# A change to a kernel

A Trainium2 kernel in raw Bass. Each change is traced through the code before it is run; then its result is given, and at the end why.

## The inputs

From the reference program:

~~~python
kernel_name = 'mk_gps_d2_gnn_r32_a1f4c3'
~~~

The reference program's inputs, by name, type and shape:

~~~text
x: float32 [3125, 256]
src: int32 [53125]
dst: int32 [53125]
L0_gnn_eps_down: float32 []
L0_gnn_W1_down: float32 [256, 64]
L0_gnn_lng_down: float32 [64]
L0_gnn_lnb_down: float32 [64]
L0_gnn_W2_down: float32 [64, 256]
L0_gnn_eps_up: float32 []
L0_gnn_W1_up: float32 [256, 64]
L0_gnn_lng_up: float32 [64]
L0_gnn_lnb_up: float32 [64]
L0_gnn_W2_up: float32 [64, 256]
L0_gnn_ln1_g: float32 [256]
L0_gnn_ln1_b: float32 [256]
L0_gnn_ln2_g: float32 [256]
L0_gnn_ln2_b: float32 [256]
L0_gnn_dir_emb: float32 [2, 256]
L0_mix_Wqkv: float32 [768, 256]
L0_mix_ln1_g: float32 [256]
L0_mix_ln1_b: float32 [256]
L0_mix_W1: float32 [256, 256]
L0_mix_b1: float32 [256]
L0_mix_W2: float32 [256, 256]
L0_mix_b2: float32 [256]
L0_mix_ln2_g: float32 [256]
L0_mix_ln2_b: float32 [256]
L0_ffn_gamma: float32 [256]
L0_ffn_beta: float32 [256]
L0_ffn_Wr: float32 [256, 8]
L0_ffn_br: float32 [8]
L0_ffn_W1: float32 [8, 256, 512]
L0_ffn_b1: float32 [8, 512]
L0_ffn_W2: float32 [8, 512, 256]
L0_ffn_b2: float32 [8, 256]
L1_gnn_W1: float32 [256, 256]
L1_gnn_b1: float32 [256]
L1_gnn_W2: float32 [256, 256]
L1_gnn_att_src: float32 [256]
L1_gnn_att_dst: float32 [256]
L1_gnn_b2: float32 [256]
L1_mix_Wq: float32 [256, 256]
L1_mix_Wkv: float32 [512, 256]
L1_mix_Wproj: float32 [256, 256]
L1_mix_bproj: float32 [256]
L1_ffn_gate_w: float32 [256, 16]
L1_ffn_gate_b: float32 [16]
L1_ffn_w1: float32 [16, 256, 512]
L1_ffn_w2: float32 [16, 256, 512]
L1_ffn_w3: float32 [16, 512, 256]
~~~

## The kernel

This version passes the check below. Parts that the changes do not touch are left out, as marked.

~~~python
from contextlib import ExitStack
import concourse.bass as bass
from concourse import mybir
F32 = mybir.dt.float32
F32R = mybir.dt.float32r
BF16 = mybir.dt.bfloat16
F16 = mybir.dt.float16
I32 = mybir.dt.int32
ALU = mybir.AluOpType
ACT = mybir.ActivationFunctionType
AX = mybir.AxisListType
NODES = 3125
EDGES = 53125
C = 256
KC = C // 128
ROWS = 125
TILES = NODES // ROWS
GROUP = 5
# ... lines 19 to 25 left out
WINS = NODES // WIN
WPT = ROWS // WIN
CH = 128
CHUNKS = -(-EDGES // CH)
CHUNKS_PAD = CHUNKS + 4
FIXED = 4
MORE_MAX = CHUNKS
CHUNK_ROWS = 512
DMA_ROWS = 112
# ... lines 35 to 41 stand in the diff
def rows_dma(eng, out, in_, sem):
    eng.dma_start(out[0:DMA_ROWS], in_[0:DMA_ROWS]).then_inc(sem, 16)
    eng.dma_start(out[DMA_ROWS:ROWS], in_[DMA_ROWS:ROWS]).then_inc(sem, 16)
class Banks:
    def __init__(self, nc):
# ... lines 47 to 49 left out
        self.sems = [[nc.alloc_semaphore(f"signal{n}", num=n) for n in bank] for bank in BANKS]
        for bank in BANKS:
            nc.gpsimd.sem_clear(bank)
        self.arm(nc.gpsimd, 2)
        nc.all_engine_barrier()
    def arm(self, eng, count):
        self.armed = count
        eng.sem_clear(BANKS[self.stage % 2])
        for sem in self.sems[self.stage % 2][:count]:
            eng.sem_inc(sem, START)
class Memory:
# ... lines 61 to 64 left out
    def sb(self, name, shape, dt=F32):
        return self.stack.enter_context(self.nc.sbuf_tensor(f"{self.stage}_{name}", list(shape), dt))
    def ps(self, name, shape=(128, 512), dt=F32):
        return self.stack.enter_context(self.nc.psum_tensor(f"{self.stage}_{name}", list(shape), dt))
    def sem(self, name):
        assert name not in self.signals
        self.signals[name] = self.unused.pop(0)
        return self.signals[name]
# ... lines 73 to 91 left out
        last = nc.vector.scalar_tensor_tensor(out(u), out(u), rstd[:, u:u + 1], shift, ALU.mult, ALU.add)
# ... lines 93 to 111 left out
def copy_transposed(nc, dst, banks, fn=ACT.Copy, bias=None):
# ... lines 113 to 115 left out
        last = nc.scalar.activation(dst[:, k, 4 * ROWS:GROWS], banks[2][:, k * ROWS:(k + 1) * ROWS], fn, **more)
# ... lines 117 to 126 left out
def two_by_two(eng, count, body):
    with eng.Fori(0, count // 2) as i:
        body(i * 2, 0, i)
        body(i * 2 + 1, 1, i)
    body(count - 1, 0, count // 2)
def overlapped(eng, count, early, late):
    for step in early:
# ... lines 134 to 146 left out
        block = m.block()
# ... lines 148 to 163 left out
    tiles = slice(g * GROUP, (g + 1) * GROUP)
# ... lines 165 to 167 left out
def front(nc, K, stage, w_y, y_width, w_kv, w_q, y_scale, x_from=None, x_landed=None, next_sems=0):
    with ExitStack() as st:
# ... lines 170 to 181 left out
        ps_t = [m.ps(f"ps_t{i}") for i in range(3)]
        ps_y = [m.ps(f"ps_y{i}") for i in range(2)]
        ps_kv = [m.ps(f"ps_kv{i}") for i in range(2)]
        acc = m.ps("acc")
# ... lines 186 to 188 left out
        t_done, xt_ready, y_done, y_used, kv_done, kv_read, kv_exp, key_ready, key_used = (
            m.sem(n) for n in ("t_done", "xt_ready", "y_done", "y_used", "kv_done", "kv_read", "kv_exp",
                               "key_ready", "key_used"))
# ... lines 192 to 196 left out
        block = m.block()
        @block.sync
        def _(sp):
            def rows(g):
# ... lines 201 to 297 left out
            def add(g, b):
                tiles = bass.ds(g * GROUP, GROUP)
                pool.wait_ge(x_in[b], (g - b) * 32 + 64 + START)
                nc.gpsimd.tensor_tensor(K.X[:, tiles, :], K.X[:, tiles, :], K.XN[:, tiles, :], ALU.add).then_inc(x_added, 1)
                pool.wait_ge(x_added, g * 2 - 1 + START)
                nc.gpsimd.tensor_tensor(K.X[:, tiles, :], K.X[:, tiles, :], K.Y[:, tiles, :], ALU.add).then_inc(x_added, 1)
# ... lines 304 to 388 left out
        def sb(name, shape):
            return stack.enter_context(nc.sbuf_tensor("md_" + name, list(shape), F32))
# ... lines 391 to 397 left out
        self.wide = sb("wide", (ROWS, 4, C))
# ... lines 399 to 415 left out
def mix_and_down(nc, K, D):
    W, N = K.md, (TILES + 1) // 2
    WIDE = 2 * ROWS
    with ExitStack() as st:
# ... lines 420 to 434 left out
        var, neg, rstd, shift = ([m.sb(f"{n}{i}", (ROWS, 4, 2)) for i in range(4)]
                                 for n in ("var", "neg", "rstd", "shift"))
        ps_a, ps_m, ps_h, ps_o = m.ps("ps_a", (128, 1024)), m.ps("ps_m"), m.ps("ps_h"), m.ps("ps_o")
# ... lines 438 to 448 left out
        block = m.block()
# ... lines 450 to 455 left out
        def _(sp):
            for i in range(4):
                rows_dma(sp, K.adj_in[i], K.adj_t[i:i + 1].rearrange("t p n -> (t p) n"), first_in[i])
            for i in range(4):
                sp.wait_ge(first_in[i], 32 + START)
        @block.vector
        def _(dve):
# ... lines 463 to 477 left out
            def shifts(s, which):
                n = tiles(s)[1]
                dve.wait_ge(rstd_ready[which], s + 1 + START)
                v.tensor_tensor(shift[which][:, s % 4, 0:n], neg[which][:, s % 4, 0:n], rstd[which][:, s % 4, 0:n],
                                ALU.mult).then_inc(shift_ready[which], 1)
# ... lines 483 to 516 left out
            def rows(s):
                n = tiles(s)[1]
                dve.wait_ge(w_done, s + 1 + START)
                dve.wait_ge(base_done, s + 1 + START)
                if s >= 3:
                    dve.wait_ge(zr_done, s - 2 + START)
                v.tensor_tensor(row[s % 3][:, 0:n, :], ps_w[0:ROWS, 0:n * C].rearrange("p (u c) -> p u c", c=C),
                                base[s % 2][:, 0:n, :], ALU.add).then_inc(row_done, 1)
# ... lines 525 to 568 left out
        def _(act):
            def normalise(s, dst, src, which, done):
                act.wait_ge(shift_ready[which], s + 1 + START)
                for u in range(tiles(s)[1]):
                    last = nc.scalar.activation(dst[:, u, :], src[:, u, :], ACT.Identity,
                                                bias=shift[which][:, s % 4, u:u + 1],
# ... lines 575 to 616 left out
            def rows(s):
                if s >= 3:
                    act.wait_ge(g_done, s - 2 + START)
                    act.wait_ge(x1_done, s - 2 + START)
                normalise(s, zr[s % 3], row[s % 3], ROW, zr_done)
# ... lines 622 to 759 left out
            def rows(s):
                pe.wait_ge(hid_t_done, s + 1 + START)
                if s >= 1:
                    pe.wait_ge(row_done, s + START)
                for u in range(tiles(s)[1]):
                    last = nc.tensor.matmul(ps_w[0:ROWS, u * C:(u + 1) * C], hid_t[s % 2][:, u * ROWS:(u + 1) * ROWS],
                                            W.wg[:], start=True, stop=True)
                last.then_inc(w_done, 1)
# ... lines 768 to 804 left out
        low_all = m.sb("low", (CH, CHUNKS + FIXED + MORE_MAX))
        key_all = m.sb("key", (CH, CHUNKS + FIXED + MORE_MAX))
        low = low_all[:, 0:CHUNKS_PAD]
# ... lines 808 to 828 left out
        adj = [m.sb(f"tile{i}", (ROWS, TILES, ROWS), BF16) for i in range(2)]
        adj_t = [m.sb(f"tile_t{i}", (ROWS, NODES), BF16) for i in range(2)]
        ps_w = [[m.ps(f"ps_w{i}{j}") for j in range(2)] for i in range(2)]
        ps_t = [m.ps(f"ps_t{i}", (128, 1024), BF16) for i in range(3)]
# ... lines 833 to 843 left out
        keyed, one_ready, win_done, win_read, t_done, t_read, stored, t_stored, tile_used = (
            m.sem(n) for n in ("keyed", "one_ready", "win_done", "win_read", "t_done", "t_read",
                               "stored", "t_stored", "tile_used"))
        block = m.block()
# ... lines 848 to 860 left out
            def landed(t):
                sp.wait_ge(stored, t * 32 + 32 + START)
                sp.nop().then_inc(tile_used, 1)
# ... lines 864 to 866 left out
            def step(t, b):
                store_turned(t - 1, 1 - b)
                landed(t - 1)
                store(t, b)
                turned_landed(t - 1)
# ... lines 872 to 1037 left out
            def add(banks, ones, keys, start, stop):
                for bank, (a, z) in enumerate(SPLIT):
                    last = nc.tensor.matmul(banks[bank][0:ROWS, 0:z - a], ones, keys[:, a:z],
                                            start=start, stop=stop)
                return last
# ... lines 1043 to 1089 left out
def load_tiles(sp, buffers, source, arrived, used, loaded=False):
# ... lines 1091 to 1111 left out
        def sb(name, shape):
            return stack.enter_context(nc.sbuf_tensor("gu_" + name, list(shape), F32))
        self.D = D
        self.w2, self.eps1 = sb("w2", (64, C)), sb("eps1", (ROWS, 1))
        self.thin, self.wide = sb("thin", (64, 2)), sb("wide", (ROWS, 2, C))
# ... lines 1117 to 1128 left out
def gin_up(nc, K):
    cuts = [(a, min(a + 500, NODES)) for a in range(0, NODES, 500)]
    W = K.gu
    with ExitStack() as st:
        m = Memory(nc, st, "up", K.banks)
        adj_t = K.adj_in
        agg_t = m.sb("agg_t", (128, NODES))
        ps = [m.ps(f"ps{i}") for i in range(7)]
        arrived = [m.sem(f"in{i}") for i in range(4)]
        used, summed, moved, turned, w_in = (m.sem(n) for n in ("used", "summed", "moved", "turned", "w_in"))
        block = m.block()
        @block.gpsimd
        def _(pool):
            K.banks.arm(pool, SETTLE_SEMS)
        @block.sync
        def _(sp):
            W.load(sp, w_in)
            load_tiles(sp, adj_t, K.adj_t, arrived, used, loaded=True)
            sp.wait_ge(w_in, W.LOADS * 16 + START)
# ... lines 1148 to 1169 left out
        def _(act):
            for i, (a, z) in enumerate(cuts):
                act.wait_ge(summed, i + 1 + START)
                nc.scalar.activation(agg_t[:, a:z], ps[i][:, 0:z - a], ACT.Copy).then_inc(moved, 1)
# ... lines 1174 to 1194 left out
        self.layer = layer
# ... lines 1196 to 1208 left out
        wide = KC * self.hidden
# ... lines 1210 to 1218 left out
class Slots:
    def __init__(self, nc, m, K, X, banks, hots):
        self.nc, self.K, self.X = nc, K, X
        E, S = X.n, X.slot_tiles
# ... lines 1223 to 1226 left out
        self.keep, self.total, self.run = (m.sb(n, (ROWS, E, TILES)) for n in ("keep", "total", "run"))
# ... lines 1228 to 1233 left out
        self.part_i, self.part = m.sb("part_i", (ROWS, 2, TILES * 2), I32), m.sb("part", (ROWS, 2, TILES * 2))
        self.node = m.sb("node", (ROWS, TILES, 2))
        self.spare = m.sb("spare", (128, 1))
        self.place_f = m.sb("place_f", (128, 4, S))
        self.hot, self.low_hot, self.high_hot = hots
        self.ps_p, self.ps_s, self.ps_r = banks
# ... lines 1240 to 1242 left out
        nc, X, L0 = self.nc, self.X, self.X.layer == 0
# ... lines 1244 to 1253 left out
    def count(self, pe):
        nc, K, X = self.nc, self.K, self.X
        E, S = X.n, X.slot_tiles
# ... lines 1257 to 1272 left out
        nc, K, X, L0 = self.nc, self.K, self.X, self.X.layer == 0
        v, E = nc.vector, X.n
        pick, gate, both, keep, total, run = self.pick, self.gate, self.both, self.keep, self.total, self.run
# ... lines 1276 to 1278 left out
        part_i, part, node, spare, place_f = self.part_i, self.part, self.node, self.spare, self.place_f
        hot, low_hot, high_hot = self.hot, self.low_hot, self.high_hot
        ps_p, ps_s, ps_r = self.ps_p, self.ps_s, self.ps_r
# ... lines 1282 to 1363 left out
        at, empty, to, from_ = (place_f[:, i, :] for i in range(4))
# ... lines 1365 to 1381 left out
def settle(nc, K, D, X):
    W, E, N = K.gu, X.n, (TILES + 1) // 2
# ... lines 1384 to 1386 left out
        wr, bias = m.sb("wr", (128, KC, E)), m.sb("bias", (ROWS, E))
# ... lines 1388 to 1394 left out
        var, neg, rstd, shift = (m.sb(n, (ROWS, 4, 3, 2)) for n in ("var", "neg", "rstd", "shift"))
        half, factor, offset = (m.sb(n, (ROWS, 3, 2)) for n in ("half", "factor", "offset"))
        logit = m.sb("logit", (ROWS, TILES, E))
        top, top_at = m.sb("top", (ROWS, TILES, 8)), m.sb("top_at", (ROWS, TILES, 8), mybir.dt.uint32)
# ... lines 1399 to 1401 left out
        ps_w, ps_t = ([m.ps(f"{n}{i}") for i in range(2)] for n in ("ps_w", "ps_t"))
        counts, found = m.ps("counts"), m.ps("found")
# ... lines 1404 to 1416 left out
        zh_done, turned, hid_t_done, w_done, w_used, zr_done, scaled, added, z_done, t_done, xt_done, l_done, l_used = (
            m.sem(n) for n in ("zh_done", "turned", "hid_t_done", "w_done", "w_used", "zr_done", "scaled", "added",
                               "z_done", "t_done", "xt_done", "l_done", "l_used"))
        gap_ready, grown_ready, half_made = m.sem("gap_ready"), m.sem("grown_ready"), m.sem("half_made")
        mv_ready, rooted, shift_ready = (m.sem(n) for n in ("mv_ready", "rooted", "shift_ready"))
        block = m.block()
# ... lines 1423 to 1552 left out
            def rows(s, step):
                if s >= 3:
                    act.wait_ge(added, s - 2 + START)
                normalise(s, step, zr[s % 3], lambda u: row[s % 3][:, u, :], ROW, zr_done)
# ... lines 1557 to 1602 left out
            def add(s):
                t, n = tiles(s)
                pool.wait_ge(scaled, s + 1 + START)
                p.tensor_tensor(K.X[:, t:t + n, :], K.X[:, t:t + n, :], zr[s % 3][:, 0:n, :], ALU.add).then_inc(added, 1)
# ... lines 1607 to 1672 left out
def route(nc, K, D, X, sums):
    E = X.n
    with ExitStack() as st:
        m = Memory(nc, st, "route1", K.banks)
        wr = m.sb("wr", (128, KC, E))
        bias = m.sb("bias", (ROWS, E))
# ... lines 1679 to 1683 left out
        top, top_at = m.sb("top", (ROWS, GROUP, 8)), m.sb("top_at", (ROWS, GROUP, 8), mybir.dt.uint32)
        at_f = m.sb("at_f", (ROWS, GROUP, 8))
        gap, grown, denom = (m.sb(n, (ROWS, GROUP)) for n in ("gap", "grown", "denom"))
        ps_t = [m.ps(f"ps_t{i}") for i in range(3)]
# ... lines 1688 to 1690 left out
        w_in, var_ready, std_ready, row_ready, saved, t_done, xt_ready, l_done, l_used, gap_ready, grown_ready = (
# ... lines 1692 to 1695 left out
        block = m.block()
# ... lines 1697 to 1720 left out
        def _(pool):
            slots.number(pool)
            K.banks.arm(pool, EXPERTS_SEMS)
# ... lines 1724 to 1810 left out
def experts(nc, K, D, X, sums, next_sems, landed_x=None):
    L0, H = X.layer == 0, X.hidden
    HB = H // 128
    with ExitStack() as st:
        m = Memory(nc, st, f"experts{X.layer}", K.banks)
        rows = [m.sb(f"rows{i}", (128, C)) for i in range(8)]
# ... lines 1817 to 1822 left out
        ps_t = [m.ps(f"ps_t{i}") for i in range(2)]
        ps_h = [[m.ps(f"ps_h{n}_{i}") for n in range(len(X.ups))] for i in range(2)]
        ps_o = [m.ps(f"ps_o{i}") for i in range(2)]
        rows_in, scattered = X.rows_in, X.scattered
        weights_in = [m.sem(f"weights_in{i}") for i in range(2)]
        turned, xt_ready, h_done, h_ready, hid_ready, o_done, o_used, out_ready, out_free = (
            m.sem(n) for n in ("turned", "xt_ready", "h_done", "h_ready", "hid_ready", "o_done", "o_used", "out_ready",
                               "out_free"))
        landed, up_copied, down_copied = (m.sem(n) for n in ("landed", "up_copied", "down_copied"))
        tick = m.sem("tick")
        block = m.block(no_gpsimd_drain=True)
# ... lines 1834 to 1916 left out
            def step(t, r, i):
                if is_tile(t + 1, X):
                    up(t + 1, r + 1)
                if is_tile(t + 2, X):
                    turn(t + 2, r + 2, i)
                down(t, r)
            in_steps(pe, X.slot_tiles, first, step)
        @block.scalar
        def _(act):
            def move(t, r):
                if not L0:
                    act.wait_ge(turned, t + 1 + START)
                    nc.scalar.activation(xt[r % 2][:].rearrange("p k s -> p (k s)"), ps_t[r % 2][:, 0:C],
                                         ACT.Copy).then_inc(xt_ready, 1)
# ... lines 1931 to 1959 left out
            def step(t, r, i):
                if is_tile(t + 2, X):
                    move(t + 2, r + 2)
                if is_tile(t + 1, X):
                    activate(t + 1, r + 1)
                if is_tile(t + 2, X):
                    copy_down(t + 2, r + 2)
            in_steps(act, X.slot_tiles, first, step)
        @block.vector
        def _(dve):
# ... lines 1970 to 2002 left out
            def move(t, r):
                if L0:
                    dve.wait_ge(turned, t + 1 + START)
                    for k in range(KC):
                        last = nc.vector.tensor_scalar(xt[r % 2][:, k, :], ps_t[r % 2][:, k * 128:(k + 1) * 128],
                                                       K.ffn_cols[:, 0, k:k + 1], K.ffn_cols[:, 1, k:k + 1],
                                                       ALU.mult, ALU.add)
                    last.then_inc(xt_ready, 1)
# ... lines 2011 to 2017 left out
            def step(t, r, i):
                if is_tile(t + 2, X):
                    move(t + 2, r + 2)
                if is_tile(t + 1, X):
                    product(t + 1, r + 1)
                if is_tile(t + 3, X):
                    copy_up(t + 3, r + 3)
                result(t, r)
            in_steps(dve, X.slot_tiles, first, step)
def mix_tail_l1(nc, K, D):
    with ExitStack() as st:
        m = Memory(nc, st, "mix1", K.banks)
        w = m.sb("w", (128, KC, C))
        bias = m.sb("bias", (ROWS, C))
# ... lines 2032 to 2035 left out
        ps_t = [m.ps(f"ps_t{i}") for i in range(3)]
        ps_a = [m.ps(f"ps_a{i}") for i in range(2)]
        ps_o = [m.ps(f"ps_o{i}") for i in range(2)]
        w_in, qt_ready, a_done, a_used, att_ready, t_done, att_t_ready, o_done, o_used = (
# ... lines 2040 to 2042 left out
        block = m.block()
# ... lines 2044 to 2055 left out
        def _(pool):
            K.banks.arm(pool, GCN_SEMS)
            def copy(g, b):
                pool.wait_ge(a_done, (g - 1) * GROUP + START)
                nc.gpsimd.tensor_copy(qt[b][:], K.QT[:, :, bass.ds(g * GROWS, GROWS)]).then_inc(qt_ready, 1)
            after_first(pool, copy)
        @block.vector
        def _(dve):
# ... lines 2064 to 2082 left out
            def project(g, b, then):
# ... lines 2084 to 2088 left out
                for u in range(GROUP):
                    t = g * GROUP + u
                    dve.wait_ge(o_done, t + 1 + START)
                    nc.vector.tensor_tensor(K.X[:, t, :], ps_o[u % 2][0:ROWS, 0:C], K.X[:, t, :],
                                            ALU.add).then_inc(o_used, 1)
            overlapped(dve, GROUPS, (attention,), project)
        @block.scalar
        def _(act):
            with act.Fori(0, GROUPS) as g:
                act.wait_ge(t_done, g + 1 + START)
                copy_transposed(nc, att_t, ps_t).then_inc(att_t_ready, 1)
        @block.tensor
        def _(pe):
# ... lines 2102 to 2116 left out
            def project(g, b, then):
                pe.wait_ge(att_ready, g + 1 + START)
                pe.wait_ge(att_t_ready, g + START)
                transpose_group(nc, K, att, ps_t).then_inc(t_done, 1)
                then(0)
                pe.wait_ge(att_t_ready, g + 1 + START)
                for u in range(GROUP):
                    t = g * GROUP + u
                    pe.wait_ge(o_used, (t if u == 0 else t - 1) + START)
# ... lines 2126 to 2128 left out
                    last.then_inc(o_done, 1)
            overlapped(pe, GROUPS, (attention,), project)
def gcn(nc, K, D):
    with ExitStack() as st:
        m = Memory(nc, st, "gcn", K.banks)
        adj = K.tiles_in
        wide = [m.sb(f"wide{i}", (ROWS, TILES * ROWS), F32R) for i in range(2)]
        bias = m.sb("bias", (ROWS, C))
        acc = m.sb("acc", (ROWS, C))
        ps = [m.ps(f"ps{i}") for i in range(2)]
        arrived = [m.sem(f"in{i}") for i in range(4)]
        b_in, widened = m.sem("b_in"), m.sem("widened")
        done, used = m.sem("done"), m.sem("used")
        block = m.block()
        @block.gpsimd
        def _(pool):
            K.banks.arm(pool, PROJECT_SEMS)
        @block.sync
        def _(sp):
            sp.dma_start(bias[:], D["L1_gnn_b1"].partition_broadcast(ROWS)).then_inc(b_in, 16)
            load_tiles(sp, adj, K.adj, arrived, widened, loaded=True)
        @block.scalar
        def _(act):
            def tile(t, c, j):
                act.wait_ge(arrived[c], j * 32 + START)
                act.wait_ge(done, t - 1 + START)
                nc.scalar.activation(wide[c % 2][:], adj[c][:], ACT.Copy).then_inc(widened, 1)
            four_by_four(act, tile)
        @block.tensor
        def _(pe):
            def tile(t, c, j):
                b = c % 2
                pe.wait_ge(widened, t + 1 + START)
                pe.wait_ge(used, t - 1 + START)
                for s in range(TILES):
                    last = nc.tensor.matmul(ps[b][0:ROWS, :], wide[b][:, s * ROWS:(s + 1) * ROWS], K.Yp[:, s, :],
                                            start=(s == 0), stop=(s == TILES - 1))
                last.then_inc(done, 1)
            four_by_four(pe, tile)
        @block.vector
        def _(dve):
            dve.wait_ge(b_in, 16 + START)
            def tile(t, b, i):
                dve.wait_ge(done, t + 1 + START)
                nc.vector.tensor_tensor(acc[:], ps[b][0:ROWS, 0:C], K.Y[:, t, :], ALU.add)
                dve.drain()
                nc.vector.tensor_tensor(acc[:], acc[:], ps[b][0:ROWS, C:2 * C], ALU.add).then_inc(used, 1)
                dve.drain()
                nc.vector.scalar_tensor_tensor(acc[:], acc[:], K.DINV[:, bass.ds(t, 1)], bias[:], ALU.mult, ALU.add)
                dve.drain()
                nc.vector.tensor_scalar(K.XN[:, t, :], acc[:], 0.0, None, ALU.max)
                dve.drain()
            two_by_two(dve, TILES, tile)
def gat_project(nc, K, D):
    with ExitStack() as st:
        m = Memory(nc, st, "gatp", K.banks)
        w = m.sb("w", (128, KC, C))
# ... lines 2186 to 2192 stand in the diff
        ps_y = [m.ps(f"ps_y{i}") for i in range(2)]
        ps_s = [m.ps(f"ps_s{i}") for i in range(2)]
        w_in, row_ready, t_done, xt_ready, y_done, y_used, wide_ready, src_done, src_read = (
            m.sem(n) for n in ("w_in", "row_ready", "t_done", "xt_ready", "y_done", "y_used", "wide_ready",
                               "src_done", "src_read"))
        count_in = [m.sem(f"count_in{i}") for i in range(4)]
        block = m.block()
        @block.sync
        def _(sp):
            sp.dma_start(w[:], D["L1_gnn_W2"].rearrange("(k p) o -> p k o", p=128)).then_inc(w_in, 16)
            sp.dma_start(at_src[:], D["L1_gnn_att_src"].partition_broadcast(128)).then_inc(w_in, 16)
            sp.dma_start(vec[:], D["L1_gnn_att_dst"].partition_broadcast(ROWS)).then_inc(w_in, 16)
            sp.wait_ge(w_in, 48 + START)
            for c in range(4):
                rows_dma(sp, K.cnt[c], K.adj_t[c:c + 1].rearrange("t p n -> (t p) n"), count_in[c])
# ... lines 2208 to 2210 left out
        def _(pool):
            K.banks.arm(pool, GAT_SEMS)
            def copy(g, b):
                pool.wait_ge(t_done, (g - 1) + START)
                nc.gpsimd.tensor_copy(row[b][:], K.XN[:, bass.ds(g * GROUP, GROUP), :]).then_inc(row_ready, 1)
            after_first(pool, copy)
        @block.scalar
        def _(act):
            with act.Fori(0, GROUPS) as g:
                act.wait_ge(t_done, g + 1 + START)
                copy_transposed(nc, xt, ps_t).then_inc(xt_ready, 1)
                act.wait_ge(src_done, g + 1 + START)
                for bank, (lo, hi) in enumerate(SPLIT):
                    last = nc.scalar.activation(K.SRC[:, bass.ds(g * GROWS + lo, hi - lo)], ps_s[bank][0:ROWS, 0:hi - lo],
                                                ACT.Copy)
                last.then_inc(src_read, 1)
# ... lines 2227 to 2232 stand in the diff
            dve.drain()
            nc.vector.tensor_copy(w_wide[:], w_src[:].unsqueeze(2).broadcast_to([128, KC, ROWS])).then_inc(wide_ready, 1)
            with dve.Fori(0, GROUPS) as g:
                for u in range(GROUP):
                    t = g * GROUP + u
                    dve.wait_ge(y_done, t + 1 + START)
                    bank = ps_y[u % 2][0:ROWS, 0:C]
# ... lines 2240 to 2249 stand in the diff
            pe.wait_ge(w_in, 48 + START)
            def group(g, b):
                rows = row[b]
                if isinstance(g, int):
                    rows = K.XN
# ... lines 2255 to 2257 left out
                transpose_group(nc, K, rows, ps_t).then_inc(t_done, 1)
                pe.wait_ge(xt_ready, g + 1 + START)
                for u in range(GROUP):
                    t = g * GROUP + u
                    pe.wait_ge(y_used, (t if u == 0 else t - 1) + START)
# ... lines 2263 to 2267 left out
                for bank, (lo, hi) in enumerate(SPLIT):
                    for k in range(KC):
                        last = nc.tensor.matmul(ps_s[bank][0:ROWS, 0:hi - lo], w_wide[:, k, :], xt[:, k, lo:hi],
                                                start=(k == 0), stop=(k == KC - 1))
                last.then_inc(src_done, 1)
            pe.wait_ge(wide_ready, 1 + START)
# ... lines 2274 to 2443 stand in the diff
    X0, X1 = Experts(0), Experts(1)
    slots = 128 * max(X0.slot_tiles, X1.slot_tiles)
    K = Kept()
    K.adj = nc.dram_tensor("adjacency", (TILES, ROWS, TILES * ROWS), BF16).ap()
    K.adj_t = nc.dram_tensor("adjacency_t", (TILES, ROWS, NODES), BF16).ap()
    K.rows_dram = nc.dram_tensor("expert_rows", (TILES, ROWS, C), F32).ap()
    K.pair = nc.dram_tensor("pair", (2 * NODES + 128, C), F32).ap()
    K.banks = Banks(nc)
    for n, X in enumerate((X0, X1)):
        X.rows_in, X.scattered = K.banks.zero[12 * n:12 * n + 8], K.banks.zero[12 * n + 8:12 * n + 12]
    with ExitStack() as all_:
        def sb(stack, name, shape, dt=F32):
            return stack.enter_context(nc.sbuf_tensor(name, list(shape), dt))
        K.X = sb(all_, "X", (ROWS, TILES, C))
# ... lines 2458 to 2464 stand in the diff
        K.kv = sb(all_, "kv", (128, KC, KVW))
# ... lines 2466 to 2473 stand in the diff
                with ExitStack() as conv:
                    K.Yp = whole[:, :, 128:256].bitcast(BF16)
                    K.QT = sb(conv, "QT0", (128, KC, NODES))
                    front(nc, K, "front0", D["L0_gnn_W1_down"], 64, D["L0_mix_Wkv"], D["L0_mix_Wq"], None, D["x"],
                          next_sems=ADJ_SEMS)
                    K.md = MixDown(nc, conv, D)
                    build_adjacency(nc, K, D)
                    K.X1 = K.XN
                    K.adj_in = [sb(conv, f"adj_in{i}", (ROWS, NODES), BF16) for i in range(4)]
# ... lines 2483 to 2489 left out
            with ExitStack() as early:
# ... lines 2491 to 2493 left out
                front(nc, K, "front1", D["L1_gnn_W1"], C, D["L1_mix_Wkv"], D["L1_mix_Wq"], K.DINV,
                      x_landed=x_landed, next_sems=TAIL1_SEMS)
                mix_tail_l1(nc, K, D)
                gcn(nc, K, D)
            K.SRC = sb(layer, "SRC", (ROWS, NODES))
# ... lines 2499 to 2505 left out
def lay_out(inputs):
# ... lines 2507 to 2524 left out
    src, dst = a.pop("src"), a.pop("dst")
# ... lines 2526 to 2529 left out
    rows = np.full(CHUNK_ROWS * CH, NODES, np.int32)
# ... lines 2531 to 2545 left out
~~~

## The check

Each version is built for the chip and then run in the instruction-level simulator with its race detector on. The run must end, and the outputs must be finite and agree with the reference within bounds. A version can fail by a data race, a semaphore race, a deadlock, NaN or inf, wrong values, a read of memory that it has not written, or a refusal by the build. The simulator fills memory that was never written with NaN and refuses most reads of bytes that still belong to an earlier tile.

## Change 1, to the kernel above

~~~diff
--- before.py
+++ after.py
@@ -35,7 +35,7 @@
 START = 4
 ZERO = range(120, 152)
 BANKS = (range(152, 200), range(200, 248))
-FRONT_SEMS, ADJ_SEMS, MIX_SEMS, UP_SEMS, ROUTE_SEMS, EXPERTS_SEMS, TAIL1_SEMS, GCN_SEMS, PROJECT_SEMS, GAT_SEMS, SETTLE_SEMS = 25, 35, 48, 12, 26, 30, 14, 10, 15, 16, 48
+FRONT_SEMS, ADJ_SEMS, MIX_SEMS, UP_SEMS, ROUTE_SEMS, EXPERTS_SEMS, TAIL1_SEMS, GCN_SEMS, PROJECT_SEMS, GAT_SEMS, SETTLE_SEMS = 25, 35, 48, 12, 26, 30, 14, 10, 15, 22, 48
 LN_EPS = 1e-5
 PAIRS = ((0, 2), (2, 4), (4, 5))
 SPLIT = ((0, 500), (500, 625))
@@ -2186,7 +2186,7 @@
         vec = m.sb("vec", (ROWS, C))
         row = [m.sb(f"row{i}", (ROWS, GROUP, C)) for i in range(2)]
         xt = m.sb("xt", (128, KC, GROWS))
-        prod, dots = m.sb("prod", (ROWS, GROUP, C)), m.sb("dots", (ROWS, GROUP))
+        prod, dots, src_dots = m.sb("prod", (ROWS, GROUP, C)), m.sb("dots", (ROWS, GROUP)), m.sb("src_dots", (ROWS, GROUP))
         at_src, w_prod = m.sb("at_src", (128, C)), m.sb("w_prod", (128, KC, C))
         w_src, w_wide = m.sb("w_src", (128, KC)), m.sb("w_wide", (128, KC, ROWS))
         ps_t = [m.ps(f"ps_t{i}") for i in range(3)]
@@ -2227,6 +2227,7 @@
         @block.vector
         def _(dve):
             dve.wait_ge(w_in, 48 + START)
+            nc.vector.memset(K.Y_one[:, :, C:C + 1], 1.0)
             for k in range(KC):
                 nc.vector.tensor_tensor_reduce(out=w_prod[:, k, :], in0=w[:, k, :], in1=at_src[:], scale=1.0, scalar=0.0,
                                                op0=ALU.mult, op1=ALU.add, accum_out=w_src[:, k:k + 1])
@@ -2240,10 +2241,14 @@
                     nc.vector.tensor_scalar(K.Y[:, t, :], bank, 0.0, None, ALU.add)
                     nc.vector.tensor_tensor_reduce(out=prod[:, u, :], in0=bank, in1=vec[:], scale=1.0, scalar=0.0,
                                                    op0=ALU.mult, op1=ALU.add,
-                                                   accum_out=dots[:, u:u + 1]).then_inc(y_used, 1)
+                                                   accum_out=dots[:, u:u + 1])
+                    nc.vector.tensor_tensor_reduce(out=prod[:, u, :], in0=bank, in1=at_src[0:ROWS, :], scale=1.0, scalar=0.0,
+                                                   op0=ALU.mult, op1=ALU.add,
+                                                   accum_out=src_dots[:, u:u + 1]).then_inc(y_used, 1)
                 dve.drain()
                 tiles = bass.ds(g * GROUP, GROUP)
                 nc.vector.tensor_copy(K.AT_DST[:, tiles], dots[:])
+                nc.vector.tensor_copy(K.AT_SRC[:, tiles], src_dots[:])
                 dve.drain()
         @block.tensor
         def _(pe):
@@ -2274,170 +2279,220 @@
             group(0, 0)
             after_first(pe, group)
 def gat(nc, K, D):
-    quads = [(a, min(a + 4, TILES)) for a in range(0, TILES, 4)]
-    NQ = len(quads)
+    groups = [(0, 1)] + [(a, a + 3) for a in range(1, TILES, 3)]
+    NG, UNITS, SPAN = len(groups), 5, TILES // 5
     with ExitStack() as st:
         m = Memory(nc, st, "gat", K.banks)
         cnt = K.cnt
+        spare = K.XN[:].rearrange("p t c -> p (t c)")
+        score = spare[:, 0:NODES]
+        full = SPAN * 3 * ROWS
+        once = [m.sb(f"once{i}", (ROWS, full)) for i in range(3)]
+        fifth = [spare[:, NODES:NODES + full], m.sb("fifth", (ROWS, full))[:]]
+        adj = [m.sb(f"adj{i}", (ROWS, 3, TILES, ROWS), BF16) for i in range(2)]
+        ab = [m.sb(f"ab{i}", (ROWS, 2, 3 * ROWS)) for i in range(2)]
+        diag = [m.sb(f"diag{i}", (ROWS, 2, ROWS)) for i in range(3)]
         absent = m.sb("absent", (ROWS, NODES), BF16)
-        score = [m.sb(f"score{i}", (ROWS, NODES)) for i in range(2)]
-        prob = [m.sb(f"prob{i}", (ROWS, NODES)) for i in range(2)]
-        prob_t = m.sb("prob_t", (ROWS, NODES))
+        greatest, top, low = (m.sb(n, (ROWS, TILES)) for n in ("greatest", "top", "low"))
+        shift = m.sb("shift", (ROWS, TILES, 2))
+        fifth_src = m.sb("fifth_src", (ROWS, TILES))
         bias = m.sb("bias", (ROWS, C))
-        small = m.sb("small", (ROWS, 2, 8))
-        acc = m.sb("acc", (ROWS, C))
-        ps_t = [m.ps(f"ps_t{i}") for i in range(4)]
-        ps_o = [m.ps(f"ps_o{i}") for i in range(2)]
+        inv = m.sb("inv", (ROWS, 2, 3))
+        acc = m.sb("acc", (ROWS, 3, C))
+        ps_o = [m.ps(f"ps_o{i}", (128, 3 * 512)) for i in range(2)]
+        ps_r = [m.ps(f"ps_r{i}") for i in range(2)]
         arrived = [m.sem(f"in{i}") for i in range(4)]
-        b_in, scored, first_exp, exped, weighed, t_done, t_read, o_done, o_used = (
-            m.sem(n) for n in ("b_in", "scored", "first_exp", "exped", "weighed", "t_done",
-                               "t_read", "o_done", "o_used"))
+        adj_in = [m.sem(f"adj_in{i}") for i in range(2)]
+        b_in, fifth_ready, masked, shifted, diag_done, rows_done, copied, own_added = (
+            m.sem(n) for n in ("b_in", "fifth_ready", "masked", "shifted", "diag_done", "rows_done", "copied",
+                               "own_added"))
+        exped, maxed, weighed, unit_done, evicted = (
+            m.sem(n) for n in ("exped", "maxed", "weighed", "unit_done", "evicted"))
         block = m.block()
-        @block.gpsimd
-        def _(pool):
-            K.banks.arm(pool, ROUTE_SEMS)
-        greatest, dst, top, low, shift1, shift5, total, inv = range(8)
-        def cell(b, n):
-            return small[:, b, n:n + 1]
+        scores_after, rows_after, copies_after = {}, {}, {}
+        for u, t in ((0, 1), (2, 2), (4, 3)):
+            scores_after[0, u] = t
+        rows_after[0, 4] = copies_after[0, 4] = 1
+        for u in range(UNITS):
+            scores_after[1, u] = 4 + u
+        rows_after[1, 3], copies_after[1, 3] = 2, 2
+        for g in range(2, NG - 1):
+            for u in range(3):
+                if 3 * g + 3 + u < TILES:
+                    scores_after[g, u] = 3 * g + 3 + u
+            rows_after[g, 1], copies_after[g, 2] = g + 1, g + 1
+        def size(g):
+            return groups[g][1] - groups[g][0]
+        def landed(g):
+            return START + 32 * sum(size(h) for h in range(g % 2, g + 1, 2))
         @block.sync
         def _(sp):
             sp.dma_start(bias[:], D["L1_gnn_b2"].partition_broadcast(ROWS)).then_inc(b_in, 16)
-            load_tiles(sp, cnt, K.adj_t, arrived, weighed, loaded=True)
+            def blocks(g):
+                for i, t in enumerate(range(*groups[g])):
+                    rows_dma(sp, adj[g % 2][:, i, :, :].rearrange("p s d -> p (s d)"),
+                             K.adj[t:t + 1].rearrange("t p n -> (t p) n"), adj_in[g % 2])
+            def counts(t):
+                if t + 4 < TILES:
+                    sp.wait_ge(masked, t + 1 + START)
+                    rows_dma(sp, cnt[t % 4], K.adj_t[t + 4:t + 5].rearrange("t p n -> (t p) n"), arrived[t % 4])
+            blocks(0)
+            blocks(1)
+            counts(0)
+            counts(1)
+            for g in range(NG):
+                for u in range(UNITS):
+                    if (g, u) in scores_after and scores_after[g, u] >= 2:
+                        counts(scores_after[g, u])
+                if g + 2 < NG:
+                    sp.wait_ge(weighed, UNITS * (g + 1) + START)
+                    blocks(g + 2)
+            for c in range(4):
+                sp.wait_ge(arrived[c], ((TILES + 3 - c) // 4 - 1) * 32 + START)
+            for b in range(2):
+                sp.wait_ge(adj_in[b], landed(NG - 1 - (NG - 1 - b) % 2))
         @block.vector
         def _(dve):
             v = nc.vector
-            def own_loop(t, b, c, use):
-                dve.wait_ge(arrived[c], (use - 1) * 32 + START)
-                own = cnt[c][:, bass.ds(t * ROWS, ROWS)]
+            def scores(t):
+                dve.wait_ge(arrived[t % 4], t // 4 * 32 + START)
+                own = cnt[t % 4][:, t * ROWS:(t + 1) * ROWS]
                 v.tensor_tensor(own, own, K.ident_b[0:ROWS, 0:ROWS], ALU.add)
-                v.tensor_copy(cell(b, dst), K.AT_DST[:, bass.ds(t, 1)])
-            def mask(c):
-                v.tensor_scalar(absent[:], cnt[c][:], 0.0, -1e30, ALU.is_equal, ALU.mult)
-            def scores(b):
-                v.tensor_tensor_reduce(out=score[b][:], in0=absent[:], in1=K.SRC[:], scale=1.0, scalar=-3e38,
-                                       op0=ALU.add, op1=ALU.max, accum_out=cell(b, greatest))
-            def greatest_score(b):
-                v.tensor_tensor(cell(b, top), cell(b, greatest), cell(b, dst), ALU.add)
-            def shifts(b):
-                v.scalar_tensor_tensor(cell(b, low), cell(b, top), 0.2, cell(b, top), ALU.mult, ALU.max)
-                dve.drain()
-                v.tensor_tensor(cell(b, shift1), cell(b, dst), cell(b, low), ALU.subtract)
-                v.scalar_tensor_tensor(cell(b, shift5), cell(b, dst), 0.2, cell(b, low), ALU.mult,
-                                       ALU.subtract).then_inc(scored, 1)
-            def weigh(t, b, c):
-                dve.wait_ge(exped, t + 1 + START)
-                v.tensor_tensor(score[b][:], score[b][:], prob[b][:], ALU.max)
-                dve.drain()
-                v.tensor_tensor_reduce(out=prob[b][:], in0=score[b][:], in1=cnt[c][:], scale=1.0, scalar=0.0,
-                                       op0=ALU.mult, op1=ALU.add, accum_out=cell(b, total)).then_inc(weighed, 1)
-            def guard(b):
-                v.tensor_scalar(cell(b, inv), cell(b, total), 1e-16, None, ALU.add)
-            def invert(b):
-                v.reciprocal(cell(b, inv), cell(b, inv))
-            def divide(t, b):
-                dve.wait_ge(o_done, t + 1 + START)
-                v.scalar_tensor_tensor(acc[:], ps_o[b][0:ROWS, 0:C], cell(b, inv), bias[:], ALU.mult,
-                                       ALU.add).then_inc(o_used, 1)
-            def add(t):
-                v.scalar_tensor_tensor(K.X[:, t, :], acc[:], 0.0, K.X[:, t, :], ALU.max, ALU.add)
-            def step(j, r):
-                t, b = j * 4 + r, r % 2
-                after = not isinstance(t, int) or t + 1 < TILES
-                before, finish = (not isinstance(t, int) or t >= n for n in (1, 2))
-                if after:
-                    own_loop(t + 1, 1 - b, (r + 1) % 4, j + (r + 1) // 4 + 1)
-                dve.drain()
-                if after:
-                    mask((r + 1) % 4)
-                if before:
-                    guard(1 - b)
-                dve.drain()
-                if after:
-                    scores(1 - b)
-                if before:
-                    invert(1 - b)
-                if finish:
-                    divide(t - 2, b)
-                dve.drain()
-                if after:
-                    greatest_score(1 - b)
-                if finish:
-                    add(t - 2)
-                dve.drain()
-                if after:
-                    shifts(1 - b)
-                weigh(t, b, r % 4)
+                dve.drain()
+                v.tensor_scalar(absent[:], cnt[t % 4][:], 0.0, -1e30, ALU.is_equal, ALU.mult).then_inc(masked, 1)
+                dve.drain()
+                v.tensor_tensor_reduce(out=score, in0=absent[:], in1=K.SRC[:], scale=1.0, scalar=-3e38,
+                                       op0=ALU.add, op1=ALU.max, accum_out=greatest[:, t:t + 1])
+                dve.drain()
+                v.tensor_tensor(top[:, t:t + 1], greatest[:, t:t + 1], K.AT_DST[:, t:t + 1], ALU.add)
+                dve.drain()
+                v.scalar_tensor_tensor(low[:, t:t + 1], top[:, t:t + 1], 0.2, top[:, t:t + 1], ALU.mult, ALU.max)
+                dve.drain()
+                v.tensor_tensor(shift[:, t, 0:1], K.AT_DST[:, t:t + 1], low[:, t:t + 1], ALU.subtract)
+                v.scalar_tensor_tensor(shift[:, t, 1:2], K.AT_DST[:, t:t + 1], 0.2, low[:, t:t + 1], ALU.mult,
+                                       ALU.subtract).then_inc(shifted, 1)
+            def copy_rows(g):
+                wide = size(g) * ROWS
+                dve.wait_ge(rows_done, g + 1 + START)
+                if g >= 2:
+                    dve.wait_ge(exped, UNITS * (g - 1) + START)
+                for n in range(2):
+                    last = v.tensor_copy(ab[g % 2][:, n, 0:wide], ps_r[n][0:ROWS, 0:wide])
+                last.then_inc(copied, 1)
+            def weigh(g, u):
+                n, k = size(g), UNITS * g + u
+                dve.wait_ge(maxed, k + 1 + START)
+                dve.wait_ge(own_added, groups[g][1] + START)
+                e = once[k % 3][:, 0:SPAN * n * ROWS].rearrange("p (s t d) -> p s t d", s=SPAN, t=n)
+                for i in range(n):
+                    last = v.tensor_tensor(e[:, :, i, :], e[:, :, i, :], adj[g % 2][:, i, u * SPAN:(u + 1) * SPAN, :],
+                                           ALU.mult)
+                last.then_inc(weighed, 1)
+            def evict(g):
+                a, n = groups[g][0], size(g)
+                dve.wait_ge(unit_done, UNITS * (g + 1) + START)
+                out = ps_o[g % 2][0:ROWS, :].rearrange("p (i w) -> p i w", w=512)
+                v.tensor_scalar(inv[:, g % 2, 0:n], out[:, 0:n, C], 1e-16, None, ALU.add)
+                dve.drain()
+                v.reciprocal(inv[:, g % 2, 0:n], inv[:, g % 2, 0:n])
+                dve.drain()
+                for i in range(n):
+                    last = v.scalar_tensor_tensor(acc[:, i, :], out[:, i, 0:C], inv[:, g % 2, i:i + 1], bias[:],
+                                                  ALU.mult, ALU.add)
+                last.then_inc(evicted, 1)
+                dve.drain()
+                v.scalar_tensor_tensor(K.X[:, a:a + n, :], acc[:, 0:n, :], 0.0, K.X[:, a:a + n, :], ALU.max, ALU.add)
+            v.tensor_scalar(fifth_src[:], K.AT_SRC[:], 0.2, None, ALU.mult).then_inc(fifth_ready, 1)
+            scores(0)
+            copy_rows(0)
             dve.wait_ge(b_in, 16 + START)
-            own_loop(0, 0, 0, 1)
-            dve.drain()
-            mask(0)
-            dve.drain()
-            scores(0)
-            dve.drain()
-            greatest_score(0)
-            dve.drain()
-            shifts(0)
-            step(0, 0)
-            step(0, 1)
-            with dve.Fori(0, TILES // 4 - 1) as j:
-                for r in range(2, 6):
-                    step(j, r)
-            for r in range(2, 5):
-                step(TILES // 4 - 1, r)
-            divide(TILES - 2, 1)
-            dve.drain()
-            add(TILES - 2)
-            guard(0)
-            dve.drain()
-            invert(0)
-            dve.drain()
-            divide(TILES - 1, 0)
-            dve.drain()
-            add(TILES - 1)
+            for g in range(NG):
+                for u in range(UNITS):
+                    weigh(g, u)
+                    if (g, u) in scores_after:
+                        scores(scores_after[g, u])
+                    if (g, u) in copies_after:
+                        copy_rows(copies_after[g, u])
+                    if u == 1 and g:
+                        evict(g - 1)
+            evict(NG - 1)
+        @block.gpsimd
+        def _(pool):
+            p = nc.gpsimd
+            K.banks.arm(pool, ROUTE_SEMS)
+            def diagonal(t):
+                pool.wait_ge(shifted, t + 1 + START)
+                if t >= 3:
+                    pool.wait_ge(rows_done, ((t - 3) + 2) // 3 + 1 + START)
+                p.tensor_tensor(diag[t % 3][:], K.ident_f[0:ROWS, 0:ROWS].unsqueeze(1).broadcast_to([ROWS, 2, ROWS]),
+                                shift[:, t, :].unsqueeze(2).broadcast_to([ROWS, 2, ROWS]), ALU.mult).then_inc(diag_done, 1)
+            def own_loops(g):
+                pool.wait_ge(adj_in[g % 2], landed(g))
+                for i, t in enumerate(range(*groups[g])):
+                    own = adj[g % 2][:, i, t, :]
+                    p.tensor_tensor(own, own, K.ident_b[0:ROWS, 0:ROWS], ALU.add).then_inc(own_added, 1)
+            def greater(g, u):
+                k, wide = UNITS * g + u, SPAN * size(g) * ROWS
+                pool.wait_ge(exped, k + 1 + START)
+                p.tensor_tensor(once[k % 3][:, 0:wide], once[k % 3][:, 0:wide], fifth[k % 2][:, 0:wide],
+                                ALU.max).then_inc(maxed, 1)
+            diagonal(0)
+            for g in range(NG):
+                own_loops(g)
+                for u in range(UNITS):
+                    greater(g, u)
+                    before = (g, u - 1) if u else (g - 1, UNITS - 1)
+                    if before in scores_after:
+                        diagonal(scores_after[before])
         @block.scalar
         def _(act):
-            def exponentials(t, b):
-                act.wait_ge(scored, t + 1 + START)
-                if not isinstance(t, int) or t >= 2:
-                    act.wait_ge(t_done, (t - 1) * NQ + START)
-                nc.scalar.activation(prob[b][:], score[b][:], ACT.Exp, bias=cell(b, shift1)).then_inc(first_exp, 1)
-                act.wait_ge(first_exp, t + 1 + START)
-                nc.scalar.activation(score[b][:], score[b][:], ACT.Exp, bias=cell(b, shift5),
-                                     scale=0.2).then_inc(exped, 1)
-            def move(t):
-                for n, (a, z) in enumerate(quads):
-                    act.wait_ge(t_done, t * NQ + n + 1 + START)
-                    nc.scalar.activation(prob_t[:, a * ROWS:z * ROWS], ps_t[n % 4][0:ROWS, 0:(z - a) * ROWS],
-                                         ACT.Copy).then_inc(t_read, 1)
-            exponentials(0, 0)
-            exponentials(1, 1)
-            move(0)
-            exponentials(2, 0)
-            move(1)
-            with act.Fori(1, TILES // 2) as i:
-                exponentials(i * 2 + 1, 1)
-                move(i * 2)
-                exponentials(i * 2 + 2, 0)
-                move(i * 2 + 1)
-            move(TILES - 1)
+            act.wait_ge(fifth_ready, 1 + START)
+            for g in range(NG):
+                wide = size(g) * ROWS
+                act.wait_ge(copied, g + 1 + START)
+                for u in range(UNITS):
+                    k = UNITS * g + u
+                    if k >= 3:
+                        act.wait_ge(unit_done, k - 2 + START)
+                    if k >= 2:
+                        act.wait_ge(maxed, k - 1 + START)
+                    for s in range(SPAN):
+                        at = u * SPAN + s
+                        part = slice(s * wide, (s + 1) * wide)
+                        nc.scalar.activation(once[k % 3][:, part], ab[g % 2][:, 0, 0:wide], ACT.Exp,
+                                             bias=K.AT_SRC[:, at:at + 1])
+                        last = nc.scalar.activation(fifth[k % 2][:, part], ab[g % 2][:, 1, 0:wide], ACT.Exp,
+                                                    bias=fifth_src[:, at:at + 1])
+                    last.then_inc(exped, 1)
         @block.tensor
         def _(pe):
-            def tile(t, b, i):
-                pe.wait_ge(weighed, t + 1 + START)
-                for n, (a, z) in enumerate(quads):
-                    pe.wait_ge(t_read, t * NQ + max(n - 3, 0) + START)
-                    for s in range(a, z):
-                        last = nc.tensor.transpose(ps_t[n % 4][0:ROWS, (s - a) * ROWS:(s - a + 1) * ROWS],
-                                                   prob[b][:, s * ROWS:(s + 1) * ROWS], K.ident_f[0:ROWS, 0:ROWS])
-                    last.then_inc(t_done, 1)
-                pe.wait_ge(o_used, (t if b == 0 else t - 1) + START)
-                for n, (a, z) in enumerate(quads):
-                    pe.wait_ge(t_read, t * NQ + n + 1 + START)
-                    for s in range(a, z):
-                        last = nc.tensor.matmul(ps_o[b][0:ROWS, 0:C], prob_t[:, s * ROWS:(s + 1) * ROWS],
-                                                K.Y[:, s, :], start=(s == 0), stop=(s == TILES - 1))
-                last.then_inc(o_done, 1)
-            two_by_two(pe, TILES, tile)
+            def rows(g):
+                if g:
+                    pe.wait_ge(copied, g + START)
+                for i, t in enumerate(range(*groups[g])):
+                    pe.wait_ge(diag_done, t + 1 + START)
+                    for n in range(2):
+                        last = nc.tensor.matmul(ps_r[n][0:ROWS, i * ROWS:(i + 1) * ROWS], K.ones[0:ROWS, 0:ROWS],
+                                                diag[t % 3][:, n, :], start=True, stop=True)
+                last.then_inc(rows_done, 1)
+            def unit(g, u):
+                n, k = size(g), UNITS * g + u
+                pe.wait_ge(weighed, k + 1 + START)
+                if u == 0 and g >= 2:
+                    pe.wait_ge(evicted, g - 1 + START)
+                for s in range(SPAN):
+                    at = u * SPAN + s
+                    for i in range(n):
+                        last = nc.tensor.matmul(ps_o[g % 2][0:ROWS, i * 512:i * 512 + C + 1],
+                                                once[k % 3][:, (s * n + i) * ROWS:(s * n + i + 1) * ROWS],
+                                                K.Y_one[:, at, :], start=(at == 0), stop=(at == TILES - 1))
+                last.then_inc(unit_done, 1)
+            rows(0)
+            for g in range(NG):
+                for u in range(UNITS):
+                    unit(g, u)
+                    if (g, u) in rows_after:
+                        rows(rows_after[g, u])
 class Kept:
     pass
 def program(nc, D, result):
@@ -2458,7 +2513,7 @@
         K.ident_f, K.ident_b = sb(all_, "ident_f", (128, 128)), sb(all_, "ident_b", (128, 128), BF16)
         K.number_row, K.number_f = sb(all_, "number_row", (128, 128), F16), sb(all_, "number_f", (128, 128))
         K.zeros, K.ones = sb(all_, "zeros", (1, 512)), sb(all_, "ones", (128, 128))
-        K.DEG, K.DINV, K.AT_DST = (sb(all_, n, (ROWS, TILES)) for n in ("DEG", "DINV", "AT_DST"))
+        K.DEG, K.DINV, K.AT_DST, K.AT_SRC = (sb(all_, n, (ROWS, TILES)) for n in ("DEG", "DINV", "AT_DST", "AT_SRC"))
         K.slot_gate = sb(all_, "slot_gate", (128, slots // 128))
         K.slot_src, K.slot_dst = (sb(all_, n, (128, slots // 128), I32) for n in ("slot_src", "slot_dst"))
         K.place, K.loads, K.ends = (sb(all_, n, (1, 64), I32) for n in ("place", "loads", "ends"))
@@ -2466,8 +2521,8 @@
         constants(nc, K)
         K.ffn_cols = sb(all_, "ffn_cols", (128, 2, KC))
         with ExitStack() as layer:
-            K.XN, K.Y = sb(layer, "XN", (ROWS, TILES, C)), sb(layer, "Y", (ROWS, TILES, C))
-            whole = K.Y
+            K.XN, K.Y_one = sb(layer, "XN", (ROWS, TILES, C)), sb(layer, "Y", (ROWS, TILES, C + 2))[:, :, 0:C + 1]
+            whole = K.Y_one[:, :, 0:C]
             with ExitStack() as first:
                 K.Y, K.AGG = whole[:, :, 0:64], whole[:, :, 64:128]
                 K.gu = GinUp(nc, first, D)
~~~

### Trace

**Step 1, the hunks in order.**
- Constants: `GAT_SEMS` goes 16 to 22.
- `gat_project` memory: `src_dots` (ROWS, GROUP) is new.
- `gat_project` vector: a memset writes the last column of `K.Y_one`. A second `tensor_tensor_reduce` reads `bank` and `at_src[0:ROWS, :]`, fills `src_dots`, and takes over `y_used`. A copy writes `K.AT_SRC`.
- `gat`: rewritten. Groups are (0,1), (1,4), ..., (22,25), so NG = 9, UNITS = 5, SPAN = 5. Scratch lies in `K.XN`. New buffers are `once` x3, `fifth` x2, `adj` x2, `ab` x2, `diag` x3. PSUM holds `ps_o` 2 x 3 banks and `ps_r` x2. There are 19 semaphores. The transposes are gone; Pool gains `diagonal`, `own_loops` and `greater`.
- `program`: `K.AT_SRC` is new; `Y` has row pitch C + 2, with `K.Y_one` and `whole` as slices of it.

**Step 2, semaphore count.** The old stage had 4 + 9 = 13 named signals under a constant of 16. The new one has 4 + 2 + 8 + 5 = 19 under 22. The surplus is 3 both times, so arming keeps up.

**Step 3, `gat_project`.** Is `y_used` still raised after the last read of `bank`? It sits on the second reduce, the last reader, and Vector is a strict FIFO. Each reduce has one PSUM tensor input, which is legal. `prod` is overwritten and never used as a value. `src_dots` is read after `dve.drain()`. `AT_SRC[p, t]` becomes Y dot `att_src`, fp32. `at_src` has landed by `w_in` 48. The ones column is written over all 25 tiles before `gat`, and `K.Y` spans only columns 0 to 255, so nothing overwrites it there.

**Step 4, space and PSUM.** `ps_o` takes 6 banks and `ps_r` 2, eight in all. Each output `i * 512 : i * 512 + 257` stays in one bank. In SBUF the stage needs 22500 + 7500 + 37500 + 6000 + 3000 + 6250 + 600 + 1024 + 24 + 3072 = 87470 bytes, against 70862 before. The persistent total includes `KVW` and left-out allocations, so it cannot be formed. X, XN, Y, SRC and four bf16 count tiles make 114500, giving 201970 of about 212,800. The rest appears to be a few KiB, which does not establish a refusal.
`spare` holds 6400 columns; `score` ends at 3125 and `fifth[0]` at 5000, so both fit apart.

**Step 5, the algebra.** `ones.T @ diag` puts `shift[d]` in every partition, the transposed layout. `K.adj` is used in `gcn` as lhsT with sources on partitions and has its own loop added separately there, so `own + ident` in `adj[..., t, :]` fits. The maximum of both exponentials is taken before the count multiplies it, and column C of the product is the total. Absent edges are now exponentiated unmasked; an overflow would need a score gap near 88, which nothing printed suggests.

**Step 6, DMA counts.** `landed(0)` = START + 32 and `landed(2)` = START + 128, matching 2 and 8 half-transfers. The final waits use `landed(8)` and `landed(7)`. Each wait asks for the full total, as the DMA page's rule on increments of 16 demands. `counts(t)` waits for `masked` t + 1, whose instruction is the last reader of `cnt[t % 4]`. For `c = 0` the last wait asks for 6 * 32, tiles 4 to 24. These close.

**Step 7, group 0 by hand (values above START).**
- Vector: `scores(0)` raises `shifted` to 1. Pool: `diagonal(0)`, `diag_done` = 1. PE: `rows(0)`, `rows_done` = 1. Vector: `copy_rows(0)`, `copied` = 1. ACT passes `copied >= 1`.
- Pool: `own_loops(0)`, then `greater(0,0)` after `exped` 1, giving `maxed` 1. Vector: `weigh(0,0)`, `scores(1)`, `shifted` = 2.
- Pool: `greater(0,1)`, and since `before` = (0,0) is in `scores_after`, `diagonal(1)`, `diag_done` = 2.
- Pool: `greater(0,2)`. Vector: `weigh(0,2)`, `scores(2)`, `shifted` = 3. Pool: `greater(0,3)`, `diagonal(2)`, `diag_done` = 3.
- ACT at k = 3 needs `unit_done` 1 and `maxed` 2; at k = 4 `unit_done` 2 and `maxed` 3. Both come. `exped` ends the group at 5.
- Pool: `greater(0,4)`; `before` = (0,3) is no key, so no diagonal follows.
- Vector: `weigh(0,4)`, `scores(3)` with `shifted` = 4, then `copy_rows(1)`.

**Step 8, the crossing into group 1.** Does anything make tile 3's diagonal before it is needed?
- Vector stands in `copy_rows(1)` at `dve.wait_ge(rows_done, g + 1 + START)`, needing `rows_done` 2.
- PE finishes `unit(0,4)` and enters `rows(1)`. It covers tiles 1, 2, 3 and its last `pe.wait_ge(diag_done, t + 1 + START)` needs `diag_done` 4. Only 3 diagonals exist.
- Pool enters g = 1: `own_loops(1)` passes, its blocks having been issued at the start. Next is `greater(1, 0)`, ahead of `diagonal(scores_after[before])`. There k = 5, so `pool.wait_ge(exped, k + 1 + START)` needs `exped` 6.
- ACT enters g = 1 with `act.wait_ge(copied, g + 1 + START)`, needing `copied` 2, which only `copy_rows(1)` gives.

The circle is: Vector waits for PE, PE for Pool's fourth diagonal, Pool for ACT's sixth unit, ACT for Vector's second copy.

**Step 9, testing the circle.** Might tile 3's diagonal be issued elsewhere? The only calls are `diagonal(0)` and the one after `greater`; key (0,4) equals `before` only at g = 1, u = 0. Might `exped` reach 6 from group 0? It rises once per u, five times. Might `copied` rise twice in `copy_rows(0)`? `last.then_inc(copied, 1)` is outside its loop. Pool cannot pass its own wait in program order. Nothing breaks the circle, and it does not depend on timing.

**Step 10, later groups, briefly.** In group 1 tile 6 is scored at (1,2), its diagonal follows `greater(1,3)`, and `rows_after[1, 3]` comes afterwards. `copies_after[1, 3]` waits for `rows(2)`, which needs `weighed` 9 and `diag_done` 7, both available. In group 2 `rows(3)` is placed at (2,1), needing tiles 7 to 9; tile 9's diagonal follows `greater(2,1)`, which is available. Only the (0,4) placement crosses a group with the rows in the same slot.

**Step 11, weighing.** The circle of step 8 is met on every schedule early in `gat`. The unseen space total is the only candidate that could come earlier, and the printed sum does not show it. The forecast is a hang, with Pool, ACT, Vector and PE all waiting at the start of group 1.

Verdict before the run: it deadlocks (chance of passing: 3 in 100).

### Result

The version was refused by the build.

~~~text
AssertionError: tensor_tensor on nc.gpsimd: max with in0 dt.float32, in1 dt.float32 and out dt.float32 has no Pool-engine datapath: with a floating-point out the Pool engine runs only pow, or add, subtract and mult on floating-point inputs (neuron-cc: NCC_IBIR766 "the Pool engine only supports pow/add/subtract/mult for float TensorTensor", or NCC_IXCG966 / NCC_IXCG083 when in0 is a 32- or 64-bit integer); use nc.vector.tensor_tensor
  line 2556, in program: gat(nc, K, D)
  line 2419, in gat: @block.gpsimd
  line 2443, in _: greater(g, u)
  line 2437, in greater: p.tensor_tensor(once[k % 3][:, 0:wide], once[k % 3][:, 0:wide], fifth[k % 2][:, 0:wide],
~~~

## Trying a fix

The message refuses `max` on the Pool engine with float32 inputs and output: float Pool `tensor_tensor` allows only pow, add, subtract and mult. Line 2437 is `greater`'s `p.tensor_tensor`, a helper the change added; 2443 is its call. Pool's other new operations are mult (`diagonal`) and add (`own_loops`).
A repair needs that maximum on Vector before `weigh` multiplies, with `maxed` still raised, because ACT counts it before reusing `fifth`. Placed in `weigh` after `exped`, it also removes step 8's circle: Pool reaches `diagonal(3)` without `exped` 6, so `diag_done` becomes 4.
In `gat_project` the second reduce overwrites `prod[:, u, :]` straight after the first. The kernel kept one `prod` slice per `u`, so that overwrite likely counts as a race; a drain orders it.

~~~diff
--- before.py
+++ after.py
@@ -2243,4 +2243,5 @@
                                                    op0=ALU.mult, op1=ALU.add,
                                                    accum_out=dots[:, u:u + 1])
+                    dve.drain()
                     nc.vector.tensor_tensor_reduce(out=prod[:, u, :], in0=bank, in1=at_src[0:ROWS, :], scale=1.0, scalar=0.0,
                                                    op0=ALU.mult, op1=ALU.add,
@@ -2382,4 +2383,8 @@
             def weigh(g, u):
                 n, k = size(g), UNITS * g + u
+                wide = SPAN * n * ROWS
+                dve.wait_ge(exped, k + 1 + START)
+                v.tensor_tensor(once[k % 3][:, 0:wide], once[k % 3][:, 0:wide], fifth[k % 2][:, 0:wide],
+                                ALU.max).then_inc(maxed, 1)
                 dve.wait_ge(maxed, k + 1 + START)
                 dve.wait_ge(own_added, groups[g][1] + START)
@@ -2432,14 +2437,8 @@
                     own = adj[g % 2][:, i, t, :]
                     p.tensor_tensor(own, own, K.ident_b[0:ROWS, 0:ROWS], ALU.add).then_inc(own_added, 1)
-            def greater(g, u):
-                k, wide = UNITS * g + u, SPAN * size(g) * ROWS
-                pool.wait_ge(exped, k + 1 + START)
-                p.tensor_tensor(once[k % 3][:, 0:wide], once[k % 3][:, 0:wide], fifth[k % 2][:, 0:wide],
-                                ALU.max).then_inc(maxed, 1)
             diagonal(0)
             for g in range(NG):
                 own_loops(g)
                 for u in range(UNITS):
-                    greater(g, u)
                     before = (g, u - 1) if u else (g - 1, UNITS - 1)
                     if before in scores_after:
~~~

Pool keeps only add and mult, so the refusal goes. `maxed` still rises once per unit, and Vector waits for it between the maximum and the product. At the first crossing Pool waits only for `shifted` 4 and `rows_done` 1 before tile 3's diagonal, so `copy_rows(1)` can finish. No buffer or semaphore is added. The remaining risks are left-out users of the wider `Y`, an unseen race, and the unmasked exponentials; a pass is more likely than not. Chance of passing: 70 in 100.

The patched version passed the check.

The run confirms that the float max may stand on Vector and that the check ends; the patched version was not run on a chip. It cures the refusal. It takes back the move of the maximum to Pool: the maximum and the product now both stand on Vector. "Pool waits only for `shifted` 4 and `rows_done` 1" omits `own_loops(1)`'s wait on `adj_in[1]`. The drain was not tested alone.

## Why change 1 failed

The rule comes from the message and is applied while `gat` is built, before any ordering is tested. The GPSIMD page of the Trainium skill sends elementwise add, mul and max to the Vector engine as a choice; for a float `tensor_tensor` max the message goes further and refuses it on Pool. Before the change the maximum stood on Vector, as `v.tensor_tensor(score[b][:], score[b][:], prob[b][:], ALU.max)`.

On a chip. The build refuses this version, so no program exists and nothing reaches a chip.

The trace in hindsight. No step tested the new Pool operations for legality. Step 1 records that Pool gains `greater`, and step 7 runs `greater(0,0)` as if it built. The kernel's printed Pool compute calls use `ALU.add` or a copy and gave no example of a max.

The circle of steps 8 and 9 holds on recount, but no run met it: the build stops first, and the patched version has no wait on `exped` in Pool. Step 11 called the space total the only candidate that could come earlier. That is false: the engine check in the build comes earlier.

Step 3 passed over two adjacent Vector reduces that both write `prod[:, u, :]` with no drain or wait between them. Whether the check refuses this overwrite is open, since the patched version put a drain there and no run left it out.

To carry over. When a change puts elementwise work on the Pool engine, check each ALU operation together with its input and output dtypes against what that engine can run before tracing semaphores. By the message, a `tensor_tensor` with a floating-point output runs there only as pow, or as add, subtract or mult on floating-point inputs; a floating-point `ALU.max` is refused.
